# A change to a kernel

A Trainium2 kernel in raw Bass for eight cores. Each change is traced through the code before it is run; then its result is given, and at the end why.

## The inputs

From the reference program:

~~~python
kernel_name = 'mk_prb_d1_jaxref_1024_815be3'
def setup_inputs(seed: int = 0):
    np.random.seed(seed)
    _w = jnp.asarray
    def _L0_attn_setup():
        import jax, jax.numpy as jnp
        import numpy as np
        NUM_HEADS = 16
        EPS = 1e-06
        def _split_heads(t, h):
            b, s, d = t.shape
            return t.reshape(b, s, h, d // h).transpose(0, 2, 1, 3)
        key = jax.random.key(seed)
        ks = jax.random.split(key, 6)
        b, s, d = (4, 4096, 1024)
        scale = 1.0 / np.sqrt(d)
        return {'x': jax.random.normal(ks[0], (b, s, d), dtype=jnp.float32), 'wq': jax.random.normal(ks[1], (d, d), dtype=jnp.float32) * scale, 'wk': jax.random.normal(ks[2], (d, d), dtype=jnp.float32) * scale, 'wv': jax.random.normal(ks[3], (d, d), dtype=jnp.float32) * scale, 'wo': jax.random.normal(ks[4], (d, d), dtype=jnp.float32) * scale, 'bo': jnp.zeros((d,), dtype=jnp.float32)}
    _L0_attn_in = _L0_attn_setup()
    def _L0_ffn_setup():
        import jax, jax.numpy as jnp
        import numpy as np
        DIM = 1024
        def _reference_tuple_inner(x, W_r, W_k, W_v, mu_r, mu_k):
            B, T, C = x.shape
            x_prev = jnp.concatenate([jnp.zeros((B, 1, C), x.dtype), x[:, :-1, :]], axis=1)
            xr = mu_r * x + (1.0 - mu_r) * x_prev
            xk = mu_k * x + (1.0 - mu_k) * x_prev
            r = jax.nn.sigmoid(jnp.einsum('btc,dc->btd', xr, W_r))
            k = jnp.einsum('btc,dc->btd', xk, W_k)
            k_act = jnp.square(jax.nn.relu(k))
            out = r * jnp.einsum('btc,dc->btd', k_act, W_v)
            new_state = x[:, -1, :]
            return (out, new_state)
        key = jax.random.key(seed)
        ks = jax.random.split(key, 6)
        B, T, C = (8, 2048, DIM)
        x = jax.random.normal(ks[0], (B, T, C), dtype=jnp.float32)
        s = 1.0 / np.sqrt(C)
        W_r = jax.random.uniform(ks[1], (C, C), jnp.float32, -s, s)
        W_k = jax.random.uniform(ks[2], (C, C), jnp.float32, -s, s)
        W_v = jax.random.uniform(ks[3], (C, C), jnp.float32, -s, s)
        mu_r = jax.random.uniform(ks[4], (C,), jnp.float32)
        mu_k = jax.random.uniform(ks[5], (C,), jnp.float32)
        return {'x': x, 'W_r': W_r, 'W_k': W_k, 'W_v': W_v, 'mu_r': mu_r, 'mu_k': mu_k}
    _L0_ffn_in = _L0_ffn_setup()
    _d = {
        "L0_attn_x": _L0_attn_in["x"],
        "L0_attn_wq": _L0_attn_in["wq"],
        "L0_attn_wk": _L0_attn_in["wk"],
        "L0_attn_wv": _L0_attn_in["wv"],
        "L0_attn_wo": _L0_attn_in["wo"],
        "L0_attn_bo": _L0_attn_in["bo"],
        "L0_ffn_W_r": _L0_ffn_in["W_r"],
        "L0_ffn_W_k": _L0_ffn_in["W_k"],
        "L0_ffn_W_v": _L0_ffn_in["W_v"],
        "L0_ffn_mu_r": _L0_ffn_in["mu_r"],
        "L0_ffn_mu_k": _L0_ffn_in["mu_k"],
    }
    _x0 = _d["L0_attn_x"]
    _d["L0_attn_x"] = jax.random.normal(jax.random.fold_in(jax.random.key(seed), 1), (16, 4096, 1024), dtype=_x0.dtype)
    del _x0
    return _d
~~~

## The kernel

This version passes the check below. Parts that the changes do not touch are left out, as marked.

~~~python
import numpy as np
import ml_dtypes
import concourse.bass as bass
import concourse.mybir as mybir
from concourse.bass_utils import run_bass_kernel_spmd
F32 = mybir.dt.float32
BF16 = mybir.dt.bfloat16
AF = mybir.ActivationFunctionType
ALU = mybir.AluOpType
WNAMES = ["wq", "wk", "wv", "wo", "wr", "wkf", "wvf"]
P2W = ["wq", "wkf", "wo", "wr", "wvf"]
SEM_NAMES = [
    "d_id", "d_mu", "d_bo", "d_rw0", "d_rw1", "d_rb0", "d_rb1", "d_w0", "d_w1", "d_w2", "d_w3", "d_w4",
    "d_w5", "d_w6", "d_w7", "d_wt", "d_x0", "d_x1", "d_x2", "d_x3", "d_xw0", "d_xw1", "d_xw2", "d_t",
    "d_xn0", "d_xn1", "d_xn2", "d_xn3",
    "d_xf0", "d_xf1", "d_r0", "d_r1", "d_r2", "d_y0", "d_y1", "d_y2", "d_yl",
    "pe_t", "pe_k", "pe_v", "pe_kv",
    "pe_kvt", "pe_p", "pe_q", "pe_den", "pe_kf", "pe_r", "pe_vf", "pe_at",
    "dv_wc", "dv_mean", "dv_tmp", "dv_nv", "dv_nmr", "dv_xn", "dv_xt",
    "dv_kmin", "dv_kf", "dv_ext", "dv_pad", "dv_mr", "dv_mk", "dv_kvt", "dv_p",
    "dv_qmin", "dv_qf", "dv_eps", "dv_rc", "dv_rec", "dv_qn", "dv_u", "dv_w", "dv_y",
    "ac_wc", "ac_sq", "ac_id", "ac_ln", "ac_rstd", "ac_kexp", "ac_v",
# ... lines 23 to 25 left out
def build(S, T):
    C, NCH, TT = 1024, 8, 512
    NT = T // TT
    NG = T // 128
    GPT = TT // 128
    NTILES = S * NT
    NGG = NTILES * GPT
    KVS = 132
    VW = 144
    nc = bass.Bass("TRN2", target_bir_lowering=False)
    x_h = nc.dram_tensor("x", [S, T, C], F32, kind="ExternalInput").ap()
    w_h = {nm: nc.dram_tensor(nm, [2, 128, NCH, 512] if nm in ("wk", "wv") else [128, NCH, C],
                              F32, kind="ExternalInput").ap() for nm in WNAMES}
    bo_h = nc.dram_tensor("bo", [128, C], F32, kind="ExternalInput").ap()
    mu_h = nc.dram_tensor("mu", [128, 2 * NCH], F32, kind="ExternalInput").ap()
    ident_h = nc.dram_tensor("ident", [128, 128], BF16, kind="ExternalInput").ap()
    y_h = nc.dram_tensor("y", [S, T, C], F32, kind="ExternalOutput").ap()
    rec_h = nc.dram_tensor("rec", [2, 128, 512], BF16, kind="Internal").ap()
    xn_h = nc.dram_tensor("xn", [S, T, C], BF16, kind="Internal").ap()
    xnT_h = nc.dram_tensor("xnt", [S, 128, NCH, T], BF16, kind="Internal").ap()
    SBUF_LO, SBUF_HI = 16576, 229344
    cur = [SBUF_LO]
    def sb(name, shape, dtype, cu=cur):
        nbytes = int(np.prod(shape[1:])) * (2 if dtype == BF16 else 4)
        off = (cu[0] + 63) & ~63
        cu[0] = off + nbytes
        assert cu[0] <= SBUF_HI, (name, cu[0])
        return nc.alloc_sbuf_tensor_at(name, list(shape), dtype, offset=off).ap()
    c0 = [cur[0]]
    WT = {nm: sb("WT_" + nm, [128, NCH, 1024], BF16) for nm in P2W + ["wk", "wv"]}
    wst = [sb("wst%d" % i, [128, NCH, 512], F32, c0) for i in range(4)]
    XA = [sb("XA%d" % i, [128, NCH, 512], BF16, c0) for i in range(2)]
    PW = [WT["wk"], WT["wv"]]
    XF = [sb("XF%d" % i, [128, NCH, 528], BF16) for i in range(2)]
# ... lines 60 to 79 left out
    xn_tm = [sb("xn_tm%d" % i, [128, C], BF16, c1) for i in range(3)]
# ... lines 81 to 83 left out
    x_tm = [sb("x_tm%d" % i, [128, C], F32, c1) for i in range(4)]
# ... lines 85 to 94 left out
    PS = [nc.alloc_psum_tensor("B%d" % i, [128, 512], F32).ap() for i in range(8)]
    PB = [p.bitcast(BF16) for p in PS]
    sem = {n: nc.alloc_semaphore(name=n) for n in SEM_NAMES}
    HS = [slice(0, 512), slice(512, 1024)]
    Q4 = [slice(32 * j, 32 * j + 32) for j in range(4)]
    P_DVE = (8, 10, 12, 14)
    def p_done(s, n):
        on_dve = n in P_DVE
        before = sum((m in P_DVE) == on_dve for m in range(n + 1))
        return (sem["dv_p"], len(P_DVE) * s + before) if on_dve else (
            sem["ac_p"], (16 - len(P_DVE)) * s + before)
    P_AT = (1, 2, 4, 5)
    def rows(gg):
        return gg // NG, slice(gg % NG * 128, gg % NG * 128 + 128)
    NS = 8
    def job(gg, h):
        return NS * h + gg if gg < NS else 2 * gg + h
    def slot(gg):
        return gg if gg < NS else gg % 4
    def slot_user(gg):
        return 0 if gg < NS else gg - 7 if gg < NS + 4 else gg - 3
    NR = NTILES - 4
    def xt(ti):
        r = ti % 4 if ti < NR else ti % 2
        return XF[r][:, :, 16:528] if r < 2 else XA[r - 2]
    def xt_user(ti):
        return ti - 4 if ti < NR + 2 else ti - 2
    def xw_count(gg, r):
        return sum(g % 3 == r for g in range(NS, gg + 1))
    def norm1(gg):
        m = gg + (6 if gg < 11 else 7 if gg < 14 else 8)
        return m if m < NGG else None
    def norm2(gg):
        return {10: 17, 13: 21}.get(gg)
    def tensor(pe):
        def x_transposes(gg):
            pe.wait_ge(sem["dv_xn"], gg + 1)
            if gg > 0:
                pe.wait_ge(sem["dv_xt"], gg)
            for c in range(NCH):
                cs = slice(c * 128, (c + 1) * 128)
                t = pe.transpose(PB[7][:, cs], xn_tm[gg % 3][:, cs], ident)
            t.then_inc(sem["pe_t"], 1)
        def k_half(gg, h):
            n, X = job(gg, h), xt(gg // GPT)
            ts = slice(gg % GPT * 128, gg % GPT * 128 + 128)
            if 4 <= n < 2 * NS:
                pe.wait_ge(sem["dv_kf"], n - 3)
            elif 2 * NS <= n < 2 * NS + 2:
                pe.wait_ge(sem["ac_v"], n - 3)
            elif n >= 2 * NS + 2:
                pe.wait_ge(sem["dv_kf"], n - 1)
            b = n % 4 if n < 2 * NS else h
            for c in range(NCH):
                m = pe.matmul(PS[b][:, :], X[:, c, ts], WT["wk"][:, c, HS[h]],
                              start=(c == 0), stop=(c == NCH - 1))
            m.then_inc(sem["pe_k"], 1)
        def v_half(gg, h):
            n, X = job(gg, h), xt(gg // GPT)
            ts = slice(gg % GPT * 128, gg % GPT * 128 + 128)
            if n < 4:
                pe.wait_ge(sem["dv_kf"], 2 * NS - 3 + n)
            elif n < 2 * NS:
                pe.wait_ge(sem["ac_v"], n - 3)
            else:
                pe.wait_ge(sem["ac_v"], n - 1)
            b = n % 4 if n < 2 * NS else 2 + h
            for c in range(NCH):
                m = pe.matmul(PS[b][:, :], X[:, c, ts], WT["wv"][:, c, HS[h]],
                              start=(c == 0), stop=(c == NCH - 1))
            m.then_inc(sem["pe_v"], 1)
        def kv(gg):
            g, p = gg % NG, slot(gg)
            pe.wait_ge(sem["dv_kf"], job(gg, 1) + 1)
            pe.wait_ge(sem["ac_v"], job(gg, 1) + 1)
            if gg > 0 and g == 0:
                pe.wait_ge(sem["dv_ext"], 3 * (gg // NG))
            for pr in range(NCH):
                col = pr % 3 * KVS
                m = pe.matmul(PS[4 + pr // 3][:, col:col + 129],
                              kf_tm[p][:, pr * 128:(pr + 1) * 128], v_tm[p][:, pr, 0:129],
                              start=(g == 0 and pr % 3 == 0),
                              stop=(g == NG - 1 and (pr % 3 == 2 or pr == NCH - 1)))
            m.then_inc(sem["pe_kv"], 1)
        pe.wait_ge(sem["d_id"], 16)
        x_transposes(0)
        x_transposes(1)
        def weight_half(i):
            pe.wait_ge(sem["ac_wc"], 2 * i + 2)
            pe.wait_ge(sem["dv_wc"], 2 * i + 2)
        for h in range(2):
            weight_half(h)
            for gg in range(NS):
                if h == 0:
                    pe.wait_ge(sem["dv_xt"], gg + 1)
                k_half(gg, h)
                if h == 0 and gg == 1:
                    x_transposes(2)
                    x_transposes(3)
                if h == 0 and 2 <= gg <= 5:
                    x_transposes(gg + 2)
        for h in range(2):
            weight_half(2 + h)
            for gg in range(NS):
                v_half(gg, h)
                if h == 1 and gg > 0:
                    kv(gg - 1)
        for gg in range(NS, NGG):
            if gg % GPT == 0:
                pe.wait_ge(sem["d_t"], 16 * NCH * (gg // GPT - 1))
            for h in range(2):
                k_half(gg, h)
                v_half(gg, h)
            kv(gg - 1)
        pe.wait_ge(sem["d_wt"], 16 * 2 * len(P2W))
        for ti in range(NTILES):
            s, i, q = ti // NT, ti % NT, ti % 2
            pe.wait_ge(sem["d_xf%d" % q], 16 * (ti // 2 + 1))
            for dc in range(NCH):
                if dc >= 4:
                    pe.wait_ge(sem["dv_qf"], NCH * ti + dc - 3)
                elif ti > 0 and dc < 2:
                    pe.wait_ge(sem["ac_th"], NCH * ti - 1 + dc)
                elif ti > 0:
                    pe.wait_ge(sem["dv_u"], NCH * ti - 3 + dc)
                elif dc < 2:
                    pe.wait_ge(sem["dv_kf"], 2 * NGG - 1 + dc)
                else:
                    pe.wait_ge(sem["ac_v"], 2 * NGG - 3 + dc)
                for c in range(NCH):
                    m = pe.matmul(PS[dc % 4][:, :], WT["wq"][:, c, dc * 128:(dc + 1) * 128],
                                  XF[q][:, c, 16:528], start=(c == 0), stop=(c == NCH - 1))
                m.then_inc(sem["pe_q"], 1)
                if ti == 0 and dc == 0:
                    kv(NGG - 1)
                if i == 0 and dc == 4:
                    pe.wait_ge(sem["dv_ext"], 3 * (s + 1))
                    if ti == 0:
                        pe.wait_ge(sem["dv_xt"], NS)
                    else:
                        pe.wait_ge(sem["dv_qn"], NCH * ti)
                    for c in range(NCH):
                        t = pe.transpose(PB[7][:, c * 128:(c + 1) * 128], kvblk[s][:, c, :],
                                         ident)
                    t.then_inc(sem["pe_kvt"], 1)
            pe.wait_ge(sem["dv_mk"], NCH * (ti + 1))
            for dc in range(NCH):
                if dc >= 2:
                    pe.wait_ge(sem["ac_rl"], NCH * ti + dc - 1)
                elif ti > 0:
                    pe.wait_ge(sem["dv_w"], NCH * ti - 1 + dc)
                else:
                    pe.wait_ge(sem["dv_ext"], 3 * S)
                for c in range(NCH):
                    m = pe.matmul(PS[4 + dc % 2][:, :], WT["wkf"][:, c, dc * 128:(dc + 1) * 128],
                                  xk[:, c, :], start=(c == 0), stop=(c == NCH - 1))
                m.then_inc(sem["pe_kf"], 1)
# ... lines 252 to 259 left out
                if i == 0 and dc in P_AT:
                    for n in range(4 * P_AT.index(dc), 4 * P_AT.index(dc) + 4):
# ... lines 262 to 267 left out
                        pe.matmul(PS[n % 4][:, :], kvT[:, d, :], WT["wo"][:, d, HS[h]],
                                  start=True, stop=True).then_inc(sem["pe_p"], 1)
            def gate(hi):
                par = hi % 2
# ... lines 272 to 319 left out
    def vector(dve):
        def w_cast(i):
            dve.wait_ge(sem["d_w%d" % i], 16)
            cs = slice(4 * (i % 2) + 2, 4 * (i % 2) + 4)
            dve.tensor_copy(WT["wk" if i < 4 else "wv"][:, cs, HS[i // 2 % 2]],
                            wst[i // 2][:, cs, :]).then_inc(sem["dv_wc"], 1)
        def stats(gg):
            p = gg % 2
            dve.wait_ge(sem["ac_id"], gg + 1)
            dve.tensor_scalar(st["mean"][p], st["xsum"][p], 1.0 / C, None,
                              ALU.mult).then_inc(sem["dv_mean"], 1)
            dve.tensor_scalar(st["tmp"][p], st["sumsq"][p], -1.0 / C, None,
                              ALU.mult).then_inc(sem["dv_tmp"], 1)
            if gg >= 2:
                dve.wait_ge(sem["ac_ln"], gg - 1)
            dve.wait_ge(sem["dv_mean"], gg + 1)
            dve.wait_ge(sem["dv_tmp"], gg + 1)
            dve.scalar_tensor_tensor(st["negvar"][p], st["mean"][p], st["mean"][p],
                                     st["tmp"][p], ALU.mult, ALU.add).then_inc(sem["dv_nv"], 1)
        def apply(gg):
            p = gg % 2
            dve.wait_ge(sem["ac_rstd"], gg + 1)
            dve.tensor_scalar(st["nmr"][p], st["mean"][p], st["rstd"][p], -1.0,
                              ALU.mult, ALU.mult).then_inc(sem["dv_nmr"], 1)
            if gg >= NS + 3:
                dve.wait_ge(sem["d_xw%d" % (gg % 3)], 16 * xw_count(gg - 3, gg % 3))
            elif gg >= 3:
                dve.wait_ge(sem["pe_t"], gg - 2)
            dve.wait_ge(sem["dv_nmr"], gg + 1)
            dve.tensor_scalar(xn_tm[gg % 3], x_tm[gg % 4], st["rstd"][p], st["nmr"][p],
                              ALU.mult, ALU.add).then_inc(sem["dv_xn"], 1)
        def x_evacuate(gg):
            col = 128 * (gg % GPT)
            dve.wait_ge(sem["pe_t"], gg + 1)
            dve.tensor_copy(xt(gg // GPT)[:, :, col:col + 128],
                            PB[7][:, :]).then_inc(sem["dv_xt"], 1)
        def k_min(gg, h):
            n = job(gg, h)
            dve.wait_ge(sem["pe_k"], n + 1)
            if n >= 2:
                dve.wait_ge(sem["ac_kexp"], n - 1)
            b = n % 4 if n < 2 * NS else h
            dve.tensor_scalar(aT[n % 2], PS[b][:, :], 0.0, None, ALU.min).then_inc(sem["dv_kmin"], 1)
        def k_feature(gg, h):
            n = job(gg, h)
            dve.wait_ge(sem["ac_kexp"], n + 1)
            if gg >= NS:
                dve.wait_ge(sem["pe_kv"], slot_user(gg))
            b = n % 4 if n < 2 * NS else h
            dve.scalar_tensor_tensor(kf_tm[slot(gg)][:, HS[h]], PS[b][:, :], 0.0, eT[n % 2],
                                     ALU.max, ALU.add).then_inc(sem["dv_kf"], 1)
        def extract(s, b):
            if b == 0:
                dve.wait_ge(sem["pe_kv"], (s + 1) * NG)
            n = (3, 3, 2)[b]
            kvp = PS[4 + b][:, 0:n * KVS].rearrange("p (n w) -> p n w", w=KVS)
            pr, c0 = slice(3 * b, 3 * b + n), 34 * 3 * b
            dve.tensor_copy(kvblk[s][0:64, pr, 0:64], kvp[0:64, :, 0:64])
            dve.tensor_copy(kvblk[s][64:128, pr, 64:128], kvp[64:128, :, 64:128])
            dve.tensor_copy(km[s][0:64, c0:c0 + 34 * n - 33:34], kvp[0:64, :, 128])
            dve.tensor_copy(km[s][64:128, c0 + 1:c0 + 34 * n - 32:34],
                            kvp[64:128, :, 128]).then_inc(sem["dv_ext"], 1)
        def pad(tj):
            if tj % NT == 0:
                if tj >= 2:
                    dve.wait_ge(sem["pe_q"], NCH * (tj - 1))
                dve.memset(XF[tj % 2][:, :, 0:16], 0.0).then_inc(sem["dv_pad"], 1)
        def mix_first(lo, hi):
            for n in range(lo, hi):
                if n % 2 == 0:
                    mix_r(0, n // 2, PROD0[n // 2 % 2][0])
                else:
                    mix_k(0, n // 2, PROD0[n // 2 % 2][1])
        def mix_r(tj, c, prod):
            n = NCH * tj + c
            if c == 0:
                dve.wait_ge(sem["d_xf%d" % (tj % 2)], 16 * (tj // 2 + 1))
                dve.wait_ge(sem["dv_pad"], tj // NT + 1)
                if tj >= 2:
                    dve.wait_ge(sem["pe_r"], NCH * (tj - 1))
            dve.wait_ge(sem["ac_ar"], n + 1)
            dve.scalar_tensor_tensor(xr[tj % 2][:, c, :], XF[tj % 2][:, c, 15:527],
                                     omu[:, c:c + 1], prod, ALU.mult,
                                     ALU.add).then_inc(sem["dv_mr"], 1)
        def mix_k(tj, c, prod):
            n = NCH * tj + c
            if c == 0 and tj >= 1:
                dve.wait_ge(sem["pe_kf"], NCH * tj)
            dve.wait_ge(sem["ac_ak"], n + 1)
            dve.scalar_tensor_tensor(xk[:, c, :], XF[tj % 2][:, c, 15:527],
                                     omu[:, NCH + c:NCH + c + 1], prod, ALU.mult,
                                     ALU.add).then_inc(sem["dv_mk"], 1)
# ... lines 412 to 414 left out
        stats(1)
        x_evacuate(0)
        apply(1)
        w_cast(0)
        w_cast(1)
        x_evacuate(1)
        stats(2)
        k_min(0, 0)
# ... lines 423 to 425 left out
        apply(3)
        x_evacuate(2)
        for gg in range(1, NS):
            k_min(gg, 0)
            if gg + 3 < NS:
                stats(gg + 3)
            if gg + 2 < NS:
                x_evacuate(gg + 2)
            k_feature(gg, 0)
            if gg + 3 < NS:
# ... lines 436 to 440 left out
        for gg in range(NS):
            k_min(gg, 1)
            k_feature(gg, 1)
            if gg in (1, 2, 5, 7):
                w_cast({1: 4, 2: 5, 5: 6, 7: 7}[gg])
        stats(NS)
        for gg in range(NS, NS + 6):
            if gg + 1 < NS + 6:
                stats(gg + 1)
            apply(gg)
        dve.wait_ge(sem["d_mu"], 16)
        dve.tensor_scalar(omu, mu, -1.0, 1.0, ALU.mult, ALU.add)
        for gg in range(NS, NGG):
            if gg > NS:
                k_feature(gg - 1, 1)
                if norm2(gg - 1):
                    apply(norm2(gg - 1))
            if norm1(gg):
                stats(norm1(gg))
            if gg > NG and gg % NG == 1:
                extract(gg // NG - 1, 0)
            if gg == NGG - 2:
# ... lines 463 to 465 left out
            k_min(gg, 0)
            if gg > NG and gg % NG == 1:
                extract(gg // NG - 1, 1)
            if gg == NGG - 3:
                pad(0)
            if gg == NGG - 2:
                mix_first(3, 4)
            if gg == NGG - 1:
                mix_first(9, 10)
            k_feature(gg, 0)
            if norm1(gg):
                apply(norm1(gg))
            if gg > NG and gg % NG == 1:
                extract(gg // NG - 1, 2)
            if gg == NGG - 3:
                mix_first(0, 1)
            if gg == NGG - 2:
# ... lines 483 to 496 left out
        def q_feature(ti, dc):
            dve.wait_ge(sem["ac_qexp"], NCH * ti + dc + 1)
            if ti == 0 and dc == 0:
                dve.wait_ge(sem["pe_kv"], NGG)
            elif dc == 0:
                dve.wait_ge(sem["pe_at"], NCH * ti)
            dve.scalar_tensor_tensor(qm[:, dc, :], PS[dc % 4][:, :], 0.0, eT[dc % 2],
                                     ALU.max, ALU.add).then_inc(sem["dv_qf"], 1)
        def normalise_q(ti, dc):
            if dc % 4 == 0:
                dve.wait_ge(sem["d_rb%d" % (dc // 4)], 32 * (ti + 1))
            dve.tensor_tensor(qm[:, dc, :], qm[:, dc, :], rb[:, dc, :],
                              ALU.mult).then_inc(sem["dv_qn"], 1)
        for ti in range(NTILES):
            s, i = ti // NT, ti % NT
            for dc in range(NCH):
# ... lines 513 to 523 left out
                dve.tensor_scalar(aT[dc % 2], PS[dc % 4][:, :], 0.0, None,
                                  ALU.min).then_inc(sem["dv_qmin"], 1)
                if ti == 0 and dc == 0:
                    extract(S - 1, 0)
# ... lines 528 to 532 left out
            def p_evacuate(n):
                dve.wait_ge(sem["pe_p"], 16 * s + n + 1)
                dve.tensor_copy(PW[s][:, n // 2, HS[n % 2]],
                                PS[n % 4][:, :]).then_inc(sem["dv_p"], 1)
# ... lines 537 to 552 left out
            for hi in range(NCH * ti, NCH * (ti + 1)):
# ... lines 554 to 556 left out
                dve.scalar_tensor_tensor(th[par], th[par], 1.0, PS[2 + par][:, :],
                                         ALU.add, ALU.mult).then_inc(sem["dv_u"], 1)
                if ti + 1 < NTILES:
                    mix_r(ti + 1, c, aT[c % 2])
                    mix_k(ti + 1, c, eT[c % 2])
# ... lines 562 to 567 left out
                dve.wait_ge(sem["dv_w"], hi + 1)
                dve.tensor_tensor(xb[ga % 3][:, HS[par]], th[par], xb[ga % 3][:, HS[par]],
                                  ALU.add).then_inc(sem["dv_y"], 1)
    def scalar(act):
        def w_cast(i):
            act.wait_ge(sem["d_w%d" % i], 16)
            cs = slice(4 * (i % 2), 4 * (i % 2) + 2)
            act.activation(WT["wk" if i < 4 else "wv"][:, cs, HS[i // 2 % 2]],
                           wst[i // 2][:, cs, :], AF.Identity).then_inc(sem["ac_wc"], 1)
        def sums(gg):
            p = gg % 2
            act.wait_ge(sem["d_x%d" % (gg % 4)], 16 * (gg // 4 + 1))
            if gg >= 1:
                act.wait_ge(sem["ac_id"], gg)
            if gg >= 2:
                act.wait_ge(sem["dv_tmp"], gg - 1)
            act.activation(sq, x_tm[gg % 4], AF.Square,
                           accum_out=st["sumsq"][p]).then_inc(sem["ac_sq"], 1)
            act.wait_ge(sem["ac_sq"], gg + 1)
            act.activation(sq, x_tm[gg % 4], AF.Identity,
                           accum_out=st["xsum"][p]).then_inc(sem["ac_id"], 1)
        def rstd(gg):
            p = gg % 2
            act.wait_ge(sem["dv_nv"], gg + 1)
            if gg >= 2:
                act.wait_ge(sem["dv_xn"], gg - 1)
            act.activation(st["lnv"][p], st["negvar"][p], AF.Ln, scale=-1.0,
                           bias=epsln).then_inc(sem["ac_ln"], 1)
            act.wait_ge(sem["ac_ln"], gg + 1)
            act.activation(st["rstd"][p], st["lnv"][p], AF.Exp,
                           scale=-0.5).then_inc(sem["ac_rstd"], 1)
        def k_exp(gg, h):
            n = job(gg, h)
            act.wait_ge(sem["dv_kmin"], n + 1)
            if n >= 2:
                act.wait_ge(sem["dv_kf"], n - 1)
            act.activation(eT[n % 2], aT[n % 2], AF.Exp).then_inc(sem["ac_kexp"], 1)
        def v_evacuate(gg, h):
            n = job(gg, h)
            act.wait_ge(sem["pe_v"], n + 1)
            if gg >= NS:
                act.wait_ge(sem["pe_kv"], slot_user(gg))
            b = n % 4 if n < 2 * NS else 2 + h
            act.activation(v_tm[slot(gg)][:, 4 * h:4 * h + 4, 0:128],
                           PS[b][:, :].rearrange("p (n w) -> p n w", w=128),
                           AF.Identity).then_inc(sem["ac_v"], 1)
        def products_first(c):
            if c >= 2:
                act.wait_ge(sem["dv_mk"], c - 1)
            else:
                act.wait_ge(sem["dv_xn"], NGG - GPT + c + 1)
            products(0, c, PROD0[c % 2][0], PROD0[c % 2][1])
        def products(tj, c, pr, pk):
            if c == 0:
                act.wait_ge(sem["d_xf%d" % (tj % 2)], 16 * (tj // 2 + 1))
            act.activation(pr, XF[tj % 2][:, c, 16:528], AF.Identity,
                           scale=mu[:, c:c + 1]).then_inc(sem["ac_ar"], 1)
            act.activation(pk, XF[tj % 2][:, c, 16:528], AF.Identity,
                           scale=mu[:, NCH + c:NCH + c + 1]).then_inc(sem["ac_ak"], 1)
        act.wait_ge(sem["gp_init"], 1)
        act.activation(eT[0][:, 0:1], epsln, AF.Square)
        sums(0)
        sums(1)
        rstd(0)
        rstd(1)
        w_cast(0)
        w_cast(1)
        sums(2)
        sums(3)
        rstd(2)
        k_exp(0, 0)
        rstd(3)
        for gg in range(1, NS):
            if gg + 3 < NS:
                sums(gg + 3)
            k_exp(gg, 0)
            if gg + 3 < NS:
                rstd(gg + 3)
            if gg == 5:
                w_cast(2)
            if gg == 6:
                w_cast(3)
        for gg in range(NS):
# ... lines 651 to 653 left out
        for gg in range(NS):
            v_evacuate(gg, 0)
            if gg == 1:
                w_cast(6)
            if gg == 2:
                w_cast(7)
            if gg == 3:
                sums(8)
            if gg == 4:
                sums(9)
            if gg == 5:
                rstd(8)
            if gg == 6:
                sums(10)
                rstd(9)
        for gg in range(NS - 1):
            v_evacuate(gg, 1)
            if gg % 2 == 0:
                rstd(10 + gg // 2)
                sums(11 + gg // 2)
        for gg in range(NS, NGG):
            v_evacuate(gg - 1, 1)
            if norm1(gg) and norm1(gg) + 1 < NGG:
                sums(norm1(gg) + 1)
            if gg == NGG - 2:
                products_first(2)
# ... lines 680 to 682 left out
            if norm1(gg):
                rstd(norm1(gg))
            if gg == NGG - 2:
                products_first(3)
            v_evacuate(gg, 0)
            if norm2(gg):
                sums(norm2(gg) + 1)
            if gg == NGG - 3:
                products_first(0)
# ... lines 692 to 701 left out
        for ti in range(NTILES):
# ... lines 703 to 710 left out
            for dc in range(NCH):
# ... lines 712 to 724 left out
                if i == 0 and dc in P_AT:
                    for n in range(4 * P_AT.index(dc), 4 * P_AT.index(dc) + 4):
                        if n not in P_DVE:
                            act.wait_ge(sem["pe_p"], 16 * s + n + 1)
                            act.activation(PW[s][:, n // 2, HS[n % 2]], PS[n % 4][:, :],
                                           AF.Identity).then_inc(sem["ac_p"], 1)
            for hi in range(NCH * ti, NCH * (ti + 1)):
# ... lines 732 to 737 left out
                act.activation(th[hi % 2], PS[hi % 2][:, :], AF.Tanh,
                               scale=0.5).then_inc(sem["ac_th"], 1)
                if ti + 1 < NTILES:
                    if c >= 2:
                        act.wait_ge(sem["dv_mk"], NCH * (ti + 1) + c - 1)
# ... lines 743 to 745 left out
    def gpsimd(gp):
        gp.memset(epsln, 1e-5)
        for p in range(NS):
            gp.memset(v_tm[p][:, :, 128:129], 1.0)
        for s in range(S):
            gp.memset(km[s], 0.0)
            m = gp.memset(kvblk[s], 0.0)
        m.then_inc(sem["gp_init"], 1)
        gp.wait_ge(sem["ac_wc"], 8)
        gp.wait_ge(sem["dv_wc"], 8)
        for j, nm in enumerate(P2W):
            for h in range(2):
                gp.wait_ge(sem["pe_k"], 2 * (9 + 4 * (2 * j + h)))
                if j == len(P2W) - 1:
                    gp.wait_ge(sem["pe_v"], 2 * GPT * NR)
                    for r in (2, 3):
                        gp.wait_ge(sem["d_xn%d" % r], 16 * (NR // 4))
                gp.dma_start(WT[nm][:, :, HS[h]], w_h[nm][:, :, HS[h]]).then_inc(
                    sem["d_wt"], 16)
        gp.wait_ge(sem["d_bo"], 16)
        gp.wait_ge(sem["pe_q"], 2)
        for ga in range(NGG):
            gp.wait_ge(sem["d_r%d" % (ga % 3)], 16 * (ga // 3 + 1))
            gp.tensor_tensor(xb[ga % 3], xb[ga % 3], bo_bc, ALU.add).then_inc(sem["gp_xb"], 1)
    def sync(sp):
        def load_x(gg):
            s, r = rows(gg)
            if gg >= 4:
                sp.wait_ge(sem["dv_xn"], gg - 3)
            sp.dma_start(x_tm[gg % 4], x_h[s, r, :]).then_inc(sem["d_x%d" % (gg % 4)], 16)
        def load_xf(ti):
            s, i, q = ti // NT, ti % NT, ti % 2
            if i == 0:
                sp.dma_start(XF[q][:, :, 16:528],
                             xnT_h[s, :, :, 0:TT]).then_inc(sem["d_xf%d" % q], 16)
            else:
                sp.dma_start(XF[q][:, :, 0:528],
                             xnT_h[s, :, :, i * TT - 16:(i + 1) * TT]).then_inc(
                    sem["d_xf%d" % q], 16)
        sp.dma_start(ident, ident_h).then_inc(sem["d_id"], 16)
        def load_w(i):
            cs = slice(4 * (i % 2), 4 * (i % 2) + 4)
            sp.dma_start(wst[i // 2][:, cs, :],
                         w_h["wk" if i < 4 else "wv"][i // 2 % 2, :, cs, :]).then_inc(
                sem["d_w%d" % i], 16)
        load_x(0)
        load_x(1)
        load_w(0)
        load_w(1)
        for gg in range(2, 8):
            load_x(gg)
        for i in range(2, 8):
            load_w(i)
        sp.dma_start(mu, mu_h).then_inc(sem["d_mu"], 16)
        def spill(ti):
            s, i, r = ti // NT, ti % NT, ti % 4
            if ti < 2:
                sp.wait_ge(sem["dv_xt"], GPT * (ti + 1))
            else:
                sp.wait_ge(sem["d_t"], 16 * NCH * (ti - 1))
            if ti >= 4:
                sp.wait_ge(sem["d_xn%d" % r], 16 * (ti // 4))
            sp.dma_start(xnT_h[s, :, :, i * TT:(i + 1) * TT], xt(ti)).then_inc(
                sem["d_xn%d" % r], 16)
        def turn(ti):
            s, i, u = ti // NT, ti % NT, xt_user(ti)
            for r in range(3):
                sp.wait_ge(sem["d_xw%d" % r], 16 * xw_count(GPT * (ti + 1) - 1, r))
            if u >= 0:
                sp.wait_ge(sem["pe_v"], job(GPT * (u + 1) - 1, 1) + 1)
                sp.wait_ge(sem["d_xn%d" % (u % 4)], 16 * (u // 4 + 1))
            for c in range(NCH):
                sp.dma_start(xt(ti)[:, c, :],
                             xn_h[s, i * TT:(i + 1) * TT, c * 128:(c + 1) * 128],
                             transpose=True).then_inc(sem["d_t"], 16)
        for gg in range(4, NGG):
            if gg >= NS:
                s, r = rows(gg)
                sp.wait_ge(sem["dv_xn"], gg + 1)
                sp.dma_start(xn_h[s, r, :], xn_tm[gg % 3]).then_inc(sem["d_xw%d" % (gg % 3)], 16)
            if gg + 4 < NGG:
                load_x(gg + 4)
            if gg == NS - 1:
                spill(0)
                spill(1)
            if gg >= NS and gg % GPT == GPT - 1:
                if gg // GPT > 2:
                    spill(gg // GPT - 1)
                turn(gg // GPT)
        spill(NTILES - 1)
        sp.wait_ge(sem["pe_v"], 2 * (NGG - GPT))
        for r in range(4):
            sp.wait_ge(sem["d_xn%d" % r], 16 * (NTILES // 4))
        load_xf(0)
        def load_res(ga):
            s, r = rows(ga)
            if ga >= 3:
                sp.wait_ge(sem["d_y%d" % (ga % 3)], 16 * (ga // 3))
            sp.dma_start(xb[ga % 3], x_h[s, r, :]).then_inc(sem["d_r%d" % (ga % 3)], 16)
        sp.wait_ge(sem["dv_xn"], NGG)
        sp.wait_ge(sem["dv_mk"], NCH)
        load_res(0)
        load_res(1)
        sp.dma_start(bo_bc, bo_h).then_inc(sem["d_bo"], 16)
        for ti in range(NTILES):
            if ti + 1 < NTILES:
                if ti > 0:
                    sp.wait_ge(sem["pe_q"], NCH * ti)
                    sp.wait_ge(sem["dv_mk"], NCH * ti)
                else:
                    sp.wait_ge(sem["pe_v"], 2 * NGG)
                load_xf(ti + 1)
            q = ti % 2
# ... lines 859 to 874 left out
        for h in range(2):
            sp.wait_ge(sem["dv_y"], 2 * NGG - 1 + h)
            sp.dma_start(y_h[s, r, HS[h]], xb[(NGG - 1) % 3][:, HS[h]]).then_inc(
                sem["d_yl"], 16)
        for p in range(3):
# ... lines 880 to 888 left out
_NC_CACHE = {}
def _get_nc(S, T):
    key = (S, T)
    if key not in _NC_CACHE:
        _NC_CACHE[key] = build(S, T)
    return _NC_CACHE[key]
def kernel(L0_attn_x, L0_attn_wq, L0_attn_wk, L0_attn_wv, L0_attn_wo,
# ... lines 896 to 898 left out
    B, T, C = x.shape
    n = 8
    S = B // n
    nc = _get_nc(S, T)
    def w(a):
        return np.ascontiguousarray(np.asarray(a, dtype=np.float32))
    def blocks(a):
        return np.ascontiguousarray(w(a).reshape(C, C // 128, 128).transpose(2, 1, 0))
    def halves(a):
        b = blocks(a)
        return np.ascontiguousarray(b.reshape(128, C // 128, 2, C // 2).transpose(2, 0, 1, 3))
# ... lines 910 to 929 left out
~~~

## The check

Each version is built for the chip and then run in the instruction-level simulator with its race detector on. The run must end, and the outputs must be finite and agree with the reference within bounds. A version can fail by a data race, a semaphore race, a deadlock, NaN or inf, wrong values, a read of memory that it has not written, or a refusal by the build. The simulator fills memory that was never written with NaN and refuses most reads of bytes that still belong to an earlier tile.

## Change 1, to the kernel above

~~~diff
--- before.py
+++ after.py
@@ -11,8 +11,8 @@
 P2W = ["wq", "wkf", "wo", "wr", "wvf"]
 SEM_NAMES = [
     "d_id", "d_mu", "d_bo", "d_rw0", "d_rw1", "d_rb0", "d_rb1", "d_w0", "d_w1", "d_w2", "d_w3", "d_w4",
-    "d_w5", "d_w6", "d_w7", "d_wt", "d_x0", "d_x1", "d_x2", "d_x3", "d_xw0", "d_xw1", "d_xw2", "d_t",
-    "d_xn0", "d_xn1", "d_xn2", "d_xn3",
+    "d_w5", "d_w6", "d_w7", "d_wt", "d_x0", "d_x1", "d_x2", "d_x3", "d_xw0", "d_xw1", "d_xw2", "d_t0", "d_t1", "d_t2", "d_t3", "d_xs0", "d_xs1", "d_xs2",
+    "d_xs3",
     "d_xf0", "d_xf1", "d_r0", "d_r1", "d_r2", "d_y0", "d_y1", "d_y2", "d_yl",
     "pe_t", "pe_k", "pe_v", "pe_kv",
     "pe_kvt", "pe_p", "pe_q", "pe_den", "pe_kf", "pe_r", "pe_vf", "pe_at",
@@ -42,7 +42,6 @@
     y_h = nc.dram_tensor("y", [S, T, C], F32, kind="ExternalOutput").ap()
     rec_h = nc.dram_tensor("rec", [2, 128, 512], BF16, kind="Internal").ap()
     xn_h = nc.dram_tensor("xn", [S, T, C], BF16, kind="Internal").ap()
-    xnT_h = nc.dram_tensor("xnt", [S, 128, NCH, T], BF16, kind="Internal").ap()
     SBUF_LO, SBUF_HI = 16576, 229344
     cur = [SBUF_LO]
     def sb(name, shape, dtype, cu=cur):
@@ -113,19 +112,19 @@
         return gg if gg < NS else gg % 4
     def slot_user(gg):
         return 0 if gg < NS else gg - 7 if gg < NS + 4 else gg - 3
-    NR = NTILES - 4
+    XT = [ti % 4 for ti in range(NTILES - 4)] + [0, 1, 2, 1]
     def xt(ti):
-        r = ti % 4 if ti < NR else ti % 2
-        return XF[r][:, :, 16:528] if r < 2 else XA[r - 2]
+        return XF[XT[ti]][:, :, 16:528] if XT[ti] < 2 else XA[XT[ti] - 2]
     def xt_user(ti):
-        return ti - 4 if ti < NR + 2 else ti - 2
+        return max((t for t in range(ti) if XT[t] == XT[ti]), default=None)
     def xw_count(gg, r):
-        return sum(g % 3 == r for g in range(NS, gg + 1))
+        return sum(g % 3 == r for g in range(gg + 1))
+    NP = 12
     def norm1(gg):
-        m = gg + (6 if gg < 11 else 7 if gg < 14 else 8)
+        m = gg + (5 if gg < 9 else 6 if gg < 11 else 7 if gg < 14 else 8)
         return m if m < NGG else None
     def norm2(gg):
-        return {10: 17, 13: 21}.get(gg)
+        return {8: 14, 10: 17, 13: 21}.get(gg)
     def tensor(pe):
         def x_transposes(gg):
             pe.wait_ge(sem["dv_xn"], gg + 1)
@@ -197,19 +196,26 @@
             weight_half(2 + h)
             for gg in range(NS):
                 v_half(gg, h)
+                if h == 1 and gg in (2, 4, 6):
+                    x_transposes(NS + gg // 2 - 1)
                 if h == 1 and gg > 0:
                     kv(gg - 1)
         for gg in range(NS, NGG):
-            if gg % GPT == 0:
-                pe.wait_ge(sem["d_t"], 16 * NCH * (gg // GPT - 1))
+            if gg < NP:
+                pe.wait_ge(sem["dv_xt"], gg + 1)
+            elif gg % GPT == 0:
+                pe.wait_ge(sem["d_t%d" % (gg // GPT % 4)],
+                           16 * NCH * ((gg - NP) // (4 * GPT) + 1))
             for h in range(2):
                 k_half(gg, h)
                 v_half(gg, h)
+                if h == 0 and gg == NS:
+                    x_transposes(NP - 1)
             kv(gg - 1)
         pe.wait_ge(sem["d_wt"], 16 * 2 * len(P2W))
         for ti in range(NTILES):
             s, i, q = ti // NT, ti % NT, ti % 2
-            pe.wait_ge(sem["d_xf%d" % q], 16 * (ti // 2 + 1))
+            pe.wait_ge(sem["d_xf%d" % q], 16 * NCH * (ti // 2 + 1))
             for dc in range(NCH):
                 if dc >= 4:
                     pe.wait_ge(sem["dv_qf"], NCH * ti + dc - 3)
@@ -230,7 +236,7 @@
                 if i == 0 and dc == 4:
                     pe.wait_ge(sem["dv_ext"], 3 * (s + 1))
                     if ti == 0:
-                        pe.wait_ge(sem["dv_xt"], NS)
+                        pe.wait_ge(sem["dv_xt"], NP)
                     else:
                         pe.wait_ge(sem["dv_qn"], NCH * ti)
                     for c in range(NCH):
@@ -341,10 +347,9 @@
             dve.wait_ge(sem["ac_rstd"], gg + 1)
             dve.tensor_scalar(st["nmr"][p], st["mean"][p], st["rstd"][p], -1.0,
                               ALU.mult, ALU.mult).then_inc(sem["dv_nmr"], 1)
-            if gg >= NS + 3:
+            if gg >= 3:
+                dve.wait_ge(sem["pe_t"], min(gg - 2, NP))
                 dve.wait_ge(sem["d_xw%d" % (gg % 3)], 16 * xw_count(gg - 3, gg % 3))
-            elif gg >= 3:
-                dve.wait_ge(sem["pe_t"], gg - 2)
             dve.wait_ge(sem["dv_nmr"], gg + 1)
             dve.tensor_scalar(xn_tm[gg % 3], x_tm[gg % 4], st["rstd"][p], st["nmr"][p],
                               ALU.mult, ALU.add).then_inc(sem["dv_xn"], 1)
@@ -393,7 +398,7 @@
         def mix_r(tj, c, prod):
             n = NCH * tj + c
             if c == 0:
-                dve.wait_ge(sem["d_xf%d" % (tj % 2)], 16 * (tj // 2 + 1))
+                dve.wait_ge(sem["d_xf%d" % (tj % 2)], 16 * NCH * (tj // 2 + 1))
                 dve.wait_ge(sem["dv_pad"], tj // NT + 1)
                 if tj >= 2:
                     dve.wait_ge(sem["pe_r"], NCH * (tj - 1))
@@ -444,10 +449,12 @@
             if gg in (1, 2, 5, 7):
                 w_cast({1: 4, 2: 5, 5: 6, 7: 7}[gg])
         stats(NS)
-        for gg in range(NS, NS + 6):
-            if gg + 1 < NS + 6:
+        for gg in range(NS, NS + 5):
+            if gg + 1 < NS + 5:
                 stats(gg + 1)
             apply(gg)
+            if gg >= NS + 2:
+                x_evacuate(gg - 2)
         dve.wait_ge(sem["d_mu"], 16)
         dve.tensor_scalar(omu, mu, -1.0, 1.0, ALU.mult, ALU.add)
         for gg in range(NS, NGG):
@@ -473,6 +480,8 @@
             if gg == NGG - 1:
                 mix_first(9, 10)
             k_feature(gg, 0)
+            if gg == NS:
+                x_evacuate(NP - 1)
             if norm1(gg):
                 apply(norm1(gg))
             if gg > NG and gg % NG == 1:
@@ -576,7 +585,10 @@
                            wst[i // 2][:, cs, :], AF.Identity).then_inc(sem["ac_wc"], 1)
         def sums(gg):
             p = gg % 2
-            act.wait_ge(sem["d_x%d" % (gg % 4)], 16 * (gg // 4 + 1))
+            if gg < NP:
+                act.wait_ge(sem["d_x%d" % (gg % 4)], 16 * (gg // 4 + 1))
+            else:
+                act.wait_ge(sem["d_xs%d" % (gg % 4)], 16 * ((gg - NP) // 4 + 1))
             if gg >= 1:
                 act.wait_ge(sem["ac_id"], gg)
             if gg >= 2:
@@ -619,7 +631,7 @@
             products(0, c, PROD0[c % 2][0], PROD0[c % 2][1])
         def products(tj, c, pr, pk):
             if c == 0:
-                act.wait_ge(sem["d_xf%d" % (tj % 2)], 16 * (tj // 2 + 1))
+                act.wait_ge(sem["d_xf%d" % (tj % 2)], 16 * NCH * (tj // 2 + 1))
             act.activation(pr, XF[tj % 2][:, c, 16:528], AF.Identity,
                            scale=mu[:, c:c + 1]).then_inc(sem["ac_ar"], 1)
             act.activation(pk, XF[tj % 2][:, c, 16:528], AF.Identity,
@@ -659,18 +671,14 @@
                 w_cast(7)
             if gg == 3:
                 sums(8)
-            if gg == 4:
-                sums(9)
             if gg == 5:
                 rstd(8)
-            if gg == 6:
-                sums(10)
-                rstd(9)
+                sums(9)
         for gg in range(NS - 1):
             v_evacuate(gg, 1)
             if gg % 2 == 0:
-                rstd(10 + gg // 2)
-                sums(11 + gg // 2)
+                rstd(9 + gg // 2)
+                sums(10 + gg // 2)
         for gg in range(NS, NGG):
             v_evacuate(gg - 1, 1)
             if norm1(gg) and norm1(gg) + 1 < NGG:
@@ -751,17 +759,33 @@
             gp.memset(km[s], 0.0)
             m = gp.memset(kvblk[s], 0.0)
         m.then_inc(sem["gp_init"], 1)
-        gp.wait_ge(sem["ac_wc"], 8)
-        gp.wait_ge(sem["dv_wc"], 8)
-        for j, nm in enumerate(P2W):
-            for h in range(2):
-                gp.wait_ge(sem["pe_k"], 2 * (9 + 4 * (2 * j + h)))
-                if j == len(P2W) - 1:
-                    gp.wait_ge(sem["pe_v"], 2 * GPT * NR)
-                    for r in (2, 3):
-                        gp.wait_ge(sem["d_xn%d" % r], 16 * (NR // 4))
-                gp.dma_start(WT[nm][:, :, HS[h]], w_h[nm][:, :, HS[h]]).then_inc(
-                    sem["d_wt"], 16)
+        def load_weight(j, h):
+            nm = P2W[j]
+            gp.wait_ge(sem["pe_k"], 2 * (9 + 4 * (2 * j + h)))
+            if nm != P2W[-1]:
+                part = (slice(None), slice(None), HS[h])
+            elif h == 0:
+                gp.wait_ge(sem["pe_v"], 2 * GPT * (NTILES - 4))
+                part = (slice(None), slice(4, 8), slice(None))
+            else:
+                gp.wait_ge(sem["pe_v"], 2 * GPT * (NTILES - 1))
+                part = (slice(None), slice(0, 4), slice(None))
+            gp.dma_start(WT[nm][part], w_h[nm][part]).then_inc(sem["d_wt"], 16)
+        for gg in range(NGG):
+            s, r = rows(gg)
+            gp.wait_ge(sem["dv_xn"], gg + 1)
+            gp.dma_start(xn_h[s, r, :], xn_tm[gg % 3]).then_inc(sem["d_xw%d" % (gg % 3)], 16)
+            if NP <= gg + 4 < NGG:
+                s, r = rows(gg + 4)
+                gp.dma_start(x_tm[gg % 4], x_h[s, r, :]).then_inc(sem["d_xs%d" % (gg % 4)], 16)
+            n = (gg - 17) // 4
+            if gg >= 17 and gg % 4 == 1 and n < 2 * len(P2W) - 2:
+                if n == 0:
+                    gp.wait_ge(sem["ac_wc"], 8)
+                    gp.wait_ge(sem["dv_wc"], 8)
+                load_weight(n // 2, n % 2)
+        load_weight(len(P2W) - 1, 0)
+        load_weight(len(P2W) - 1, 1)
         gp.wait_ge(sem["d_bo"], 16)
         gp.wait_ge(sem["pe_q"], 2)
         for ga in range(NGG):
@@ -775,13 +799,12 @@
             sp.dma_start(x_tm[gg % 4], x_h[s, r, :]).then_inc(sem["d_x%d" % (gg % 4)], 16)
         def load_xf(ti):
             s, i, q = ti // NT, ti % NT, ti % 2
-            if i == 0:
-                sp.dma_start(XF[q][:, :, 16:528],
-                             xnT_h[s, :, :, 0:TT]).then_inc(sem["d_xf%d" % q], 16)
-            else:
-                sp.dma_start(XF[q][:, :, 0:528],
-                             xnT_h[s, :, :, i * TT - 16:(i + 1) * TT]).then_inc(
-                    sem["d_xf%d" % q], 16)
+            t0 = 0 if i == 0 else i * TT - 16
+            c0 = 16 if i == 0 else 0
+            for c in range(NCH):
+                sp.dma_start(XF[q][:, c, c0:528],
+                             xn_h[s, t0:(i + 1) * TT, c * 128:(c + 1) * 128],
+                             transpose=True).then_inc(sem["d_xf%d" % q], 16)
         sp.dma_start(ident, ident_h).then_inc(sem["d_id"], 16)
         def load_w(i):
             cs = slice(4 * (i % 2), 4 * (i % 2) + 4)
@@ -797,45 +820,19 @@
         for i in range(2, 8):
             load_w(i)
         sp.dma_start(mu, mu_h).then_inc(sem["d_mu"], 16)
-        def spill(ti):
-            s, i, r = ti // NT, ti % NT, ti % 4
-            if ti < 2:
-                sp.wait_ge(sem["dv_xt"], GPT * (ti + 1))
-            else:
-                sp.wait_ge(sem["d_t"], 16 * NCH * (ti - 1))
-            if ti >= 4:
-                sp.wait_ge(sem["d_xn%d" % r], 16 * (ti // 4))
-            sp.dma_start(xnT_h[s, :, :, i * TT:(i + 1) * TT], xt(ti)).then_inc(
-                sem["d_xn%d" % r], 16)
-        def turn(ti):
+        for gg in range(8, NP):
+            load_x(gg)
+        for ti in range(NP // GPT, NTILES):
             s, i, u = ti // NT, ti % NT, xt_user(ti)
             for r in range(3):
                 sp.wait_ge(sem["d_xw%d" % r], 16 * xw_count(GPT * (ti + 1) - 1, r))
-            if u >= 0:
+            if u is not None:
                 sp.wait_ge(sem["pe_v"], job(GPT * (u + 1) - 1, 1) + 1)
-                sp.wait_ge(sem["d_xn%d" % (u % 4)], 16 * (u // 4 + 1))
             for c in range(NCH):
                 sp.dma_start(xt(ti)[:, c, :],
                              xn_h[s, i * TT:(i + 1) * TT, c * 128:(c + 1) * 128],
-                             transpose=True).then_inc(sem["d_t"], 16)
-        for gg in range(4, NGG):
-            if gg >= NS:
-                s, r = rows(gg)
-                sp.wait_ge(sem["dv_xn"], gg + 1)
-                sp.dma_start(xn_h[s, r, :], xn_tm[gg % 3]).then_inc(sem["d_xw%d" % (gg % 3)], 16)
-            if gg + 4 < NGG:
-                load_x(gg + 4)
-            if gg == NS - 1:
-                spill(0)
-                spill(1)
-            if gg >= NS and gg % GPT == GPT - 1:
-                if gg // GPT > 2:
-                    spill(gg // GPT - 1)
-                turn(gg // GPT)
-        spill(NTILES - 1)
-        sp.wait_ge(sem["pe_v"], 2 * (NGG - GPT))
-        for r in range(4):
-            sp.wait_ge(sem["d_xn%d" % r], 16 * (NTILES // 4))
+                             transpose=True).then_inc(sem["d_t%d" % (ti % 4)], 16)
+        sp.wait_ge(sem["pe_v"], 2 * GPT * (NTILES - 3))
         load_xf(0)
         def load_res(ga):
             s, r = rows(ga)
~~~

### Trace

1. Hunks in order, with S=2, T=4096, NT=8, NTILES=16, GPT=4, NG=32, NGG=64, NS=8.
   - `SEM_NAMES`: `d_t` becomes `d_t0..3`, `d_xn0..3` go, `d_xs0..3` come.
   - `xnT_h` goes.
   - `XT` slot table, `xt_user`, `xw_count` from 0, `NP = 12`, `norm1`/`norm2` changed.
   - tensor: transposes of rows 8 to 11 through PB[7]; waits on `dv_xt`, `d_t%d`, `d_xf` x8, `dv_xt` NP.
   - vector: `apply` waits on both `pe_t` and `d_xw`; `mix_r` count; starting loop of 5; evacuations 8 to 11.
   - scalar: `sums` waits on `d_xs` from row 12; `products` count; start order.
   - gpsimd: xn stores, x loads from row 12, weight loads interleaved, `wvf` split by chunk.
   - sync: `load_xf` transposes from `xn_h`; spill gone; tiles 3 to 15 turned.

2. Slot table. `XT` = 0,1,2,3 three times, then 0,1,2,1. `xt_user`: tile 3 None, 4→0, 11→7, 12→8, 13→9, 14→10, 15→13. Turn 4 waits `pe_v` >= job(3,1)+1 = 12, the last V matmul of tile 0; its K matmuls are earlier on the PE, whose matmuls complete in program order by the Trainium skill's TensorE page. Turn 6 waits job(11,1)+1 = 24; turn 15 waits job(55,1)+1 = 112, the end of tile 13. Each overwrite follows its reader.

3. Do the `d_t` counts match? PE, tile 3: `d_t3` >= 128*(0//16+1) = 128. Tile 6: (24-12)//16 = 0, `d_t2` 128. Tile 7: 16//16+1 = 2, `d_t3` 256. Tile 14: 44//16+1 = 3, the third of 6,10,14. Tile 15: 48//16+1 = 4, the fourth of 3,7,11,15. Could two groups be in flight on one semaphore? Turn ti+4 waits for V of its slot's last user, which PE started only after that tile's `d_t`; for turn 15 the user is 13, past tile 11 on `d_t3`. Full counts only, no mixing.

4. xn stores. Store g and store g+3 share `d_xw{g%3}`. Store g+3 waits `dv_xn` >= g+4, and `apply(g+3)` waited `16 * xw_count(g, g%3)`, for instance apply(12): rows 0,3,6,9, 64. So only one store per semaphore is in flight. The xn_tm slot is also read by PE: apply(11) waits `pe_t` 9, apply(14) waits min(12,12)=12, which is transpose 11. Both readers of the slot are covered.

5. x loads. SP loads rows 0 to 11, three per `d_x`; row 8 waits `dv_xn` 5. gp loads row gg+4 for gg=8..59 after `dv_xn` gg+1, which implies that both `sums` passes and the apply have read x_tm[gg%4]. `sums(12)`: `d_xs0` >= 16; `sums(15)`: `d_xs3` 16; `sums(16)`: `d_xs0` 32. Row 16 is loaded after apply(12), which came after `sums(12)`, so the semaphore has been waited on. Matches.

6. Can the start-up transposes deadlock? ACT runs sums(8), rstd(8), sums(9) in V half 0; then after v_evacuate(0,1) rstd 9, sums 10; after 2, rstd 10, sums 11; after 4, rstd 11, sums 12; after 6, rstd 12, sums 13. DVE: stats 8; stats 9, apply 8; stats 10, apply 9; stats 11, apply 10, evac 8; stats 12, apply 11, evac 9; apply 12, evac 10. PE: v(2,1), T8, then v(4,1), T9, then v(6,1), T10.
   T8 needs apply 8 and `dv_xt` 8. apply 11 needs `pe_t` 9 = T8. T9 needs apply 9 and evac 8. stats 12 needs sums(12), which ACT reaches after v_evacuate(4,1); v(4,1) comes before T9 on PE. sums(12) needs `d_xs0` from gp at gg=8, after apply 8, and `dv_tmp` 11 = stats 10. rstd(12) is after v_evacuate(6,1); v(6,1) comes after T9, and T9 needs only evac 8. evac 10 needs T10: apply 10, evac 9. No cycle.

7. Row 11. PE at gg=8: k(8,0) needs `dv_xt` 9; v(8,0) needs `ac_v` 15; then T11 needs `dv_xn` 12 and `dv_xt` 11 = evac 10. DVE: stats(13), k_min, k_feature(8,0), evac 11, apply 13 (`pe_t` 11). k_feature(8,0) waits K results that PE issues before T11. gg=11 needs `dv_xt` 12. All transposes write PB[7], one at a time by `dv_xt`; K and V use banks 0 to 3, kv 4 to 6. `kvblk` transposes wait `dv_xt` 12, the new total.

8. Row order later: norm1(8)=13, norm2(8)=14, 9→15, 10→16 and 17, 11→18, 13→20 and 21, 14→22, 55→63: each once. The stats and rstd of a norm2 row are in left-out lines; the printed `apply(norm2(gg - 1))` and `sums(norm2(gg) + 1)` fit sums 15 at gg=8 and 16 at gg=9.

9. gp blocking. At gg=17 it waits casts 8+8 and `pe_k` 18 (K of row 8). K of row 8+4n needs stores at most 12+4n, already issued at 17+4n. Row 22+4n, loaded at gg=18+4n, is needed by ACT near iteration 13+4n, after that K. n runs 0 to 7 at gg=17 to 45; the last two follow the loop. `d_wt` totals 10*16 = 160 = 16*2*5.

10. `wvf` overlay. Each WT is 16 KiB and each wst 16 KiB, so four wst cover wq, wkf, wo, wr; XA0 is wvf bytes 0 to 8191 (chunks 0 to 3), XA1 chunks 4 to 7. Is `slice(4, 8)` safe early? XA1's last tile is 11, and the wait is `pe_v` 96 = rows 0 to 47. XA0's last tile is 14, wait 120 = rows 0 to 59. Both exact. The F32 to BF16 cast runs from gpsimd, where the Trainium skill's DMA page requires a cast.

11. `load_xf`. Source bytes: turn 15 waits all `d_xw` through row 63 on the same issuing SP, so all xn_h, rows 0 to 11 included, has landed. `load_xf(0)` waits `pe_v` 104 = end of tile 12, XF[0]'s last user; tiles 13 and 15 use XF[1], and load_xf(1) waits 128. Counts: 8 DMAs of 16 per load, readers wait 128*(ti//2+1); a later load waits `pe_q` and `dv_mk` of the tile two before it.

12. Is a 528-row transpose legal? 528 = 33*16; XF's row is 1056 bytes = 33*32, columns start at byte 0 or 32, the base is 64-aligned, BF16, destination SBUF, issued from SP. This meets the limits of the Trainium skill's DMA page. Printed transposes are all on SP, so one stream. Columns 0:16 for i=0 come from `pad`, disjoint from 16:528; tile 8's pad waits `pe_q` 56, the end of tile 6.

13. Removed names: every printed use of `d_xn`, `d_t`, `NR`, `xnT_h` is gone. Phase 2 buffers over x_tm or xn_tm (left out) start after `dv_xn` waits and SP's `d_xw` waits, as far as printed lines show.

14. Every moved access has its wait, counts agree and no cycle appears. The riskiest new access is the early `wvf` load into XA bytes, closed by `pe_v` 96 and 120; next the 528-row transpose, closed by 528 % 16 == 0 and 32-byte offsets. The forecast is a pass, with residual doubt for left-out lines.

Verdict before the run: it passes the check (chance of passing: 85 in 100).

### Result

The version passed the check. It also gave the right result on a Trainium2 chip.

## Why change 1 passed

A near version deadlocked:

~~~text
DeadlockException: Deadlock detected!
simulate(): machine quiescent with 5 timeline(s) still parked — deadlock:
  Core 0: DVE waits for PE, PE waits for DVE.
  Core 0: DVE is stuck at I-9608 (EventSemaphore, just before kernel.py:354): pe_t (Sem140) is 9 and must be >= 10. PE I-596 (Matmult, kernel.py:135) would add 1, but comes 28 instructions after I-568, where PE is stuck; 2 more instructions would add to it.
  Core 0: PE is stuck at I-568 (EventSemaphore, just before kernel.py:148): dv_xt (Sem158) is 8 and must be >= 9. DVE I-9615 (TensorCopy, kernel.py:359) would add 1, but comes 7 instructions after I-9608, where DVE is stuck; 3 more instructions would add to it.
[cut]
~~~

From that version to this one:

~~~diff
--- before.py
+++ after.py
@@ -197,6 +197,6 @@
             for gg in range(NS):
                 v_half(gg, h)
-                if h == 1 and gg == 4:
-                    x_transposes(NS)
+                if h == 1 and gg in (2, 4, 6):
+                    x_transposes(NS + gg // 2 - 1)
                 if h == 1 and gg > 0:
                     kv(gg - 1)
@@ -210,6 +210,6 @@
                 k_half(gg, h)
                 v_half(gg, h)
-                if h == 0 and gg + 1 < NP:
-                    x_transposes(gg + 1)
+                if h == 0 and gg == NS:
+                    x_transposes(NP - 1)
             kv(gg - 1)
         pe.wait_ge(sem["d_wt"], 16 * 2 * len(P2W))
@@ -454,7 +454,8 @@
                 stats(gg + 1)
             apply(gg)
+            if gg >= NS + 2:
+                x_evacuate(gg - 2)
         dve.wait_ge(sem["d_mu"], 16)
         dve.tensor_scalar(omu, mu, -1.0, 1.0, ALU.mult, ALU.add)
-        x_evacuate(8)
         for gg in range(NS, NGG):
             if gg > NS:
@@ -480,6 +481,6 @@
                 mix_first(9, 10)
             k_feature(gg, 0)
-            if gg + 1 < NP:
-                x_evacuate(gg + 1)
+            if gg == NS:
+                x_evacuate(NP - 1)
             if norm1(gg):
                 apply(norm1(gg))
~~~

The easiest place to break was the starting loop on DVE. `apply(12)` now also waits `min(gg - 2, NP)` = 10 on `pe_t`, which means transpose 9 must be finished. In the near version transpose 9 stands on PE behind `k_half(8, 0)` and `v_half(8, 0)`. The loop's `pe.wait_ge(sem["dv_xt"], gg + 1)` at gg = 8, ahead of `k_half(8, 0)`, asks for `dv_xt` >= 9, the increment of `x_evacuate(8)`. That is where the message finds PE, 28 instructions before the end of transpose 9; `x_transposes(9)` asks for the same count itself.

In the near version `x_evacuate(8)` stood after the whole loop, behind `apply(12)`. The message shows that cycle: DVE holds `pe_t` 9 and needs 10; PE holds `dv_xt` 8 and needs 9, and the TensorCopy that would add it comes 7 instructions after the stuck DVE wait. Each queue is blocked behind its own wait.

Here `if gg >= NS + 2:` with `x_evacuate(gg - 2)` puts evacuation 8 after `apply(10)`, ahead of `apply(11)` and `apply(12)`. Evacuation 8 needs only transpose 8, placed after `v_half(2, 1)`. Transpose 9 follows `v_half(4, 1)`, so `apply(12)` finds its count. The rule comes from the code and the message: an instruction behind a blocked wait on its own engine cannot supply that wait. The message fixes the cycle in the near version. Whether moving `x_evacuate(8)` alone would have been enough was not run.

The trace in hindsight. Step 6 decided it: it set evacuation 8 after `apply(10)` and noted that transpose 9 needs it. It worked out the `pe_t` wait of `apply(11)`, but passed over that of `apply(12)`, 10, the wait where DVE stuck in the near version; its order still covers that wait. The result settles step 12's doubt about the 528-row transpose and step 10's about the overlay, in the simulator and on the chip for the run made. Steps 8 and 13 rested partly on left-out lines: the stats and rstd of `norm2` rows, and the phase 2 buffers over `x_tm` and `xn_tm`.

To carry over. When a producer on one engine gains a wait for a consumer's progress on another, check that the instruction freeing that consumer stands ahead of the new wait in the producer's own queue. Work out the count for every trip of a short starting loop, the last included.
